# A change to a kernel

A Trainium2 kernel in raw Bass. Each change is traced through the code before it is run; then its result is given, and at the end why.

## The inputs

The reference program's inputs, by name, type and shape:

~~~text
x: float32 [32, 256, 256]
adj: bool [32, 256, 256]
L0_gnn_gamma: float32 [256]
L0_gnn_beta: float32 [256]
L0_gnn_w_qkv: float32 [1536, 256]
L0_gnn_w_out: float32 [256, 512]
L0_gnn_b_out: float32 [256]
L1_gnn_Wq: float32 [256, 256]
L1_gnn_Wk: float32 [256, 256]
L1_gnn_Wv: float32 [256, 256]
L1_gnn_Wo: float32 [256, 256]
L1_gnn_bo: float32 [256]
~~~

## The kernel

This version passes the check below. Parts that the changes do not touch are left out, as marked.

~~~python
from contextlib import ExitStack
import concourse.bass as bass
from concourse import mybir
ALU = mybir.AluOpType
ACT = mybir.ActivationFunctionType
F32 = mybir.dt.float32
F32R = mybir.dt.float32r
BF16 = mybir.dt.bfloat16
U8 = mybir.dt.uint8
P = 128
HEAD = 64
PAIR = 2 * HEAD
EPS = 1e-5
MASKED = -3.0e38
LOWEST = -3.4e38
def graph_attention(nc, x, adj, w0, wo0, w1, wo1, gamma, beta, bias0, bias1, out):
    G, N, D = x.shape
    T = N // P
    K = D // P
    assert T == 2 and K == 2
    INNER0 = w0.shape[1] // 3
    INNER1 = w1.shape[1] // 3
# ... lines 23 to 25 left out
    SCALE = HEAD ** -0.5
    STEPS = 2
    PAIRS = 3
    HEADS = 2 * PAIRS
    FIRST_TURN, LAST_TURN = -2, G + 3
    def exists(g):
        return 0 <= g < G
    def clamp(g):
        return min(max(g, 0), G)
    def pair_exists(S, q):
        n, u = divmod(S, STEPS)
        return exists(n - 2) if u and q < 2 else exists(n)
    ALL_PAIRS = [(S, q) for S in range(STEPS * FIRST_TURN, STEPS * LAST_TURN + STEPS) for q in range(PAIRS)
                 if pair_exists(S, q)]
    def pairs_to(S, q):
        return sum(1 for pair in ALL_PAIRS if pair <= (S, q))
    def heads_to(S, h):
        return 2 * pairs_to(S, h // 2) - (1 - h % 2 if pair_exists(S, h // 2) else 0)
    def parts_to(S, part):
        return sum(1 for pair in ALL_PAIRS if pair[1] in (0, 2) and pair <= (S, 2 * part))
    def latest_step(S, q):
        return max((pair[0] for pair in ALL_PAIRS if pair[1] == q and pair[0] <= S), default=None)
    JOBS = {
        ("out1", 0): (0, 0, -4), ("v0", 0): (0, 1, 0), ("v0", 1): (0, 0, 0),
        ("qk0", 3): (0, 1, 0), ("turn0", 0): (0, 0, 1), ("qk1", 0): (0, 2, -2), ("qk1", 1): (0, 3, -2),
        ("qk0", 0): (0, 4, 1),
        ("v1", 0): (1, 1, -2), ("out0", 0): (1, 0, -1),
        ("qk0", 1): (1, 1, 1), ("qk0", 2): (1, 0, 1), ("turn1", 0): (1, 2, -1),
    }
    OWN = 2
    BANKS = OWN + 3
    SPLIT = ("qk0", "qk1", "turn0", "turn1")
    def job_exists(n, j):
        return exists(n + JOBS[j][2])
    def bank_of(j):
        return JOBS[j][1]
# ... lines 62 to 71 left out
    def filled(n, j):
        return bank_jobs_before(n, j) + 1
    def drained(n, j):
        return bank_jobs_before(n, j) + job_exists(n, j)
# ... lines 76 to 81 left out
    def wait_if(eng, semaphore, count):
        if count > 0:
            eng.wait_ge(semaphore, count)
    x_d = x.rearrange("g (t p) d -> g p t d", p=P)
    adj_d = adj.rearrange("g (t p) m -> g p t m", p=P)
    out_d = out.rearrange("g (t p) d -> g p t d", p=P)
    with ExitStack() as ctx:
        def sb(name, shape, dt=F32):
            return ctx.enter_context(nc.sbuf_tensor(name, shape, dt))
        def bank(name):
            return ctx.enter_context(nc.psum_tensor(name, [P, 512], F32))
        def sem(name):
            return ctx.enter_context(nc.semaphore(name))
# ... lines 95 to 97 left out
        WEND = WO1 + PAIRS1 * D
# ... lines 99 to 114 left out
        W0_V, WO0_ALL, W1_ALL, WO1_ALL = range(4, 8)
        LATE = [W0_V, WO0_ALL, W1_ALL, WO1_ALL]
# ... lines 117 to 122 left out
        identity = sb("identity", [P, P])
# ... lines 124 to 127 left out
        bias1_rows = sb("bias1_rows", [P, T, D])
# ... lines 129 to 132 left out
        x_mid = sb("x_mid", [P, T, D])
# ... lines 134 to 138 left out
        ln_scale = sb("ln_scale", [P, 2, T])
        x_again = sb("x_again", [P, T, D])
        residual0 = sb("residual0", [P, T, D])
        residual1 = sb("residual1", [P, 3, T, D])
        y = sb("y", [P, T, D])
        adj0 = sb("adj0", [P, T, N], U8)
        adj1 = sb("adj1", [P, T, N], U8)
        mask0 = sb("mask0", [P, T, N], BF16)
        mask1 = sb("mask1", [P, T, N], BF16)
        h0T = sb("h0T", [P, K, N])
        h0T_hi = sb("h0T_hi", [P, K, N], F32R)
        h0T_lo = sb("h0T_lo", [P, K, N], F32R)
        h1T_hi = sb("h1T_hi", [P, K, N], F32R)
        h1T_lo = sb("h1T_lo", [P, K, N], F32R)
        qk0_hi = sb("qk0_hi", [P, PAIRS0, 2 * N], F32R)
# ... lines 154 to 156 left out
        values0 = sb("values0", [P, 2, T, INNER0])
        values1 = sb("values1", [P, T, INNER1])
        probs = sb("probs", [P, 2, HEADS, T, N])
        maxima = sb("maxima", [P, 2, HEADS, T])
        shift = sb("shift", [P, 2, HEADS, T])
        sums = sb("sums", [P, 2, HEADS, T])
        inverse = sb("inverse", [P, 2, HEADS, T])
# ... lines 164 to 170 left out
        jobs = [bank(f"jobs{b}") for b in range(OWN)] + head_bank[:BANKS - OWN]
# ... lines 172 to 177 left out
        adj1_loaded = sem("adj1_loaded")
        y_stored = sem("y_stored")
# ... lines 180 to 200 left out
        residual1_written = sem("residual1_written")
        mask0_written = sem("mask0_written")
        mask1_written = sem("mask1_written")
        h0T_low = sem("h0T_low")
        high_written = sem("high_written")
        job_done = [sem(f"job_done{b}") for b in range(BANKS)]
        job_drained = [sem(f"job_drained{b}") for b in range(BANKS)]
        scores_done = sem("scores_done")
        scores_taken = sem("scores_taken")
        shift_written = sem("shift_written")
        exps_written = sem("exps_written")
        inverse_written = sem("inverse_written")
        probs_written = sem("probs_written")
# ... lines 214 to 217 left out
        attn_low = sem("attn_low")
        block = ctx.enter_context(nc.Block())
        def attention_part(S, part, tile0, tile1):
            if S % STEPS:
                return tile0[:, 3, :] if part else tile1[:, :, :]
            return tile0[:, 2, :] if part else tile0[:, 0:2, :]
        def attended_part(part):
            return attended[1][:, 0:N] if part else attended[0][:, :].rearrange("p (q n) -> p q n", q=2)
        @block.sync
        def _(sp):
# ... lines 228 to 231 left out
            def one_turn(n):
# ... lines 233 to 248 left out
                if exists(n):
                    wait_if(sp, residual0_written, clamp(n))
                    sp.dma_start(x_again[:, :, :], x_d[n]).then_inc(x_again_loaded, 16)
                if exists(n - 1):
                    wait_if(sp, mask1_written, clamp(n - 1))
                    sp.dma_start(adj1[:, :, :], adj_d[n - 1]).then_inc(adj1_loaded, 16)
                if exists(n - 4):
                    sp.wait_ge(job_drained[bank_of(("out1", 0))], drained(n, ("out1", 0)))
                    sp.dma_start(out_d[n - 4], y[:, :, :]).then_inc(y_stored, 16)
            for n in range(FIRST_TURN, LAST_TURN + 1):
                one_turn(n)
            sp.wait_ge(y_stored, 16 * G)
        @block.gpsimd
        def _(pool):
# ... lines 263 to 272 left out
            def weights_low(part):
                raw, hi, lo = parts[part]
                pool.wait_ge(w_high, part + 1)
                pool.tensor_tensor(lo, raw, hi.bitcast(F32), ALU.subtract).then_inc(w_low_late, 1)
            def normalize(S, h):
                if not pair_exists(S, h // 2):
                    return
                pool.wait_ge(inverse_written, heads_to(S, h))
                head = probs[:, S % 2, h, :, :]
                pool.tensor_tensor(head, head, inverse[:, S % 2, h, :].unsqueeze(2).to_broadcast([P, T, N]),
                                   ALU.mult).then_inc(probs_written, 1)
            def scale1(g):
                if not exists(g):
                    return
                pool.wait_ge(mid_moments, g + 1)
                pool.tensor_tensor(eps_term[:, 2, :], moments[:, 2, :, 1], eps_tile[:, :], ALU.add)\
                    .then_inc(eps1_written, 1)
                pool.wait_ge(eps1_written, g + 1)
                pool.tensor_tensor(ln_scale[:, 1, :], eps_term[:, 2, :], minus_half[:, :],
                                   ALU.pow).then_inc(scale1_written, 1)
            def scale0(g):
                if not exists(g):
                    return
                pool.wait_ge(x_moments, g + 1)
                pool.tensor_tensor(eps_term[:, 0, :], moments[:, 0, :, 1], eps_tile[:, :], ALU.add)\
                    .then_inc(eps0_written, 1)
                pool.wait_ge(eps0_written, g + 1)
                pool.tensor_tensor(eps_term[:, 3, :], eps_term[:, 0, :], eps_tile[:, :], ALU.mult)\
                    .then_inc(eps_squared_written, 1)
                pool.wait_ge(eps_squared_written, g + 1)
                pool.wait_ge(relu_moments, g + 1)
                pool.tensor_tensor(eps_term[:, 1, :], eps_term[:, 3, :], moments[:, 1, :, 1],
                                   ALU.add).then_inc(var0_written, 1)
                pool.wait_ge(var0_written, g + 1)
                pool.tensor_tensor(ln_scale[:, 0, :], eps_term[:, 1, :], minus_half[:, :],
                                   ALU.pow).then_inc(scale0_written, 1)
            def add_bias0(g):
                if not exists(g):
                    return
                if g == 0:
                    pool.wait_ge(bias_loaded, 16 * 2)
                pool.wait_ge(x_again_loaded, 16 * (g + 1))
                if g > 0:
                    pool.wait_ge(job_drained[bank_of(("out0", 0))], drained(g, ("out0", 0)))
                pool.tensor_tensor(residual0[:, :, :], x_again[:, :, :], bias0_rows[:, :, :],
                                   ALU.add).then_inc(residual0_written, 1)
            def add_bias1(g):
                if not exists(g):
                    return
                pool.wait_ge(job_drained[bank_of(("out0", 0))], drained(g + 1, ("out0", 0)))
                if exists(g - 3):
                    pool.wait_ge(job_drained[bank_of(("out1", 0))], drained(g + 1, ("out1", 0)))
                pool.tensor_tensor(residual1[:, g % 3, :, :], x_mid[:, :, :], bias1_rows[:, :, :],
                                   ALU.add).then_inc(residual1_written, 1)
            for n in range(FIRST_TURN, LAST_TURN + 1):
                S = STEPS * n
                normalize(S, 0)
                normalize(S, 1)
                normalize(S, 2)
                add_bias0(n - 1)
                normalize(S, 3)
                normalize(S, 4)
                normalize(S, 5)
                add_bias1(n - 2)
                if n == FIRST_TURN + 1:
                    weights_low(W0_V)
                    weights_low(WO0_ALL)
                if n == 1:
                    weights_low(WO1_ALL)
                scale0(n + 2)
                S = STEPS * n + 1
                normalize(S, 0)
                normalize(S, 1)
                normalize(S, 2)
                scale1(n - 1)
                normalize(S, 3)
                normalize(S, 4)
                normalize(S, 5)
                if n == 0:
                    weights_low(W1_ALL)
        @block.scalar
        def _(act):
            act.dma_start(gamma_col[:, :], gamma).then_inc(gamma_beta_loaded, 16)
            act.dma_start(beta_col[:, :], beta).then_inc(gamma_beta_loaded, 16)
            def weights_high(part):
                raw, hi, _ = parts[part]
                act.wait_ge(w_loaded[part], 16 * K if part in W0_QK else 16)
                act.activation(hi, raw, ACT.Copy).then_inc(w_high, 1)
            def exps(S, h):
                if not pair_exists(S, h // 2):
                    return
                act.wait_ge(shift_written, heads_to(S, h))
                for t in range(T):
                    head = probs[:, S % 2, h, t, :]
                    last = act.activation(head, head, ACT.Exp, bias=shift[:, S % 2, h, t:t + 1], scale=SCALE,
                                          accum_out=sums[:, S % 2, h, t:t + 1])
                last.then_inc(exps_written, 1)
            def copy_turned(S, h):
                if not pair_exists(S, h // 2):
                    return
                act.wait_ge(turned_done, heads_to(S, h))
                wait_if(act, attended_done, parts_to(S - 1, 1))
                act.activation(probsT[:, h, :, :], head_bank[h][:, :].rearrange("p (t n) -> p t n", t=T),
                               ACT.Copy).then_inc(probsT_written, 1)
            def attended_high(S, part):
                if not pair_exists(S, 2 * part):
                    return
                act.wait_ge(attended_done, parts_to(S, part))
                act.activation(attention_part(S, part, attn0_hi, attn1_hi), attended_part(part),
                               ACT.Copy).then_inc(attn_high, 1)
            def job(n, j):
                name, p = j
                b = bank_of(j)
                if not job_exists(n, j):
                    return
                if name == "turn0":
                    act.wait_ge(job_drained[b], drained(n, j))
                    act.activation(h0T_hi[:, :, :], h0T[:, :, :], ACT.Copy).then_inc(high_written, 1)
                    return
                act.wait_ge(job_done[b], filled(n, j))
                if name == "qk0":
                    act.activation(qk0_hi[:, p, :], jobs[b][:, :], ACT.Copy).then_inc(high_written, 1)
                elif name == "qk1":
                    act.activation(qk1_hi[:, p, :], jobs[b][:, :], ACT.Copy).then_inc(high_written, 1)
                elif name == "turn1":
                    act.activation(h1T_hi[:, :, :], jobs[b][:, :].rearrange("p (k n) -> p k n", k=K),
                                   ACT.Relu).then_inc(high_written, 1)
                elif name == "v0":
                    act.activation(values0[:, n % 2, p, :], jobs[b][:, :], ACT.Copy).then_inc(job_drained[b], 1)
                else:
                    act.activation(values1[:, :, :], jobs[b][:, :].rearrange("p (t c) -> p t c", t=T),
                                   ACT.Copy).then_inc(job_drained[b], 1)
            for n in range(FIRST_TURN, LAST_TURN + 1):
                S = STEPS * n
# ... lines 407 to 414 left out
                exps(S, 3)
                job(n, ("v0", 0))
                exps(S, 4)
                job(n, ("v0", 1))
                exps(S, 5)
                for h in range(HEADS):
                    copy_turned(S - 1, h)
                job(n, ("qk0", 3))
                job(n, ("turn0", 0))
                if n == FIRST_TURN + 1:
                    weights_high(W0_V)
                job(n, ("qk1", 0))
                job(n, ("qk1", 1))
                job(n, ("qk0", 0))
                if n == FIRST_TURN + 1:
                    weights_high(WO0_ALL)
                S = STEPS * n + 1
                if n == 1:
                    weights_high(WO1_ALL)
                attended_high(S - 2, 0)
                attended_high(S - 2, 1)
                exps(S, 0)
                exps(S, 1)
                exps(S, 2)
                job(n, ("v1", 0))
                exps(S, 3)
                exps(S, 4)
                exps(S, 5)
                for h in range(HEADS):
                    copy_turned(S - 1, h)
                job(n, ("qk0", 1))
                job(n, ("qk0", 2))
                job(n, ("turn1", 0))
                if n == 0:
                    weights_high(W1_ALL)
        @block.vector
        def _(dve):
            def weights_low(part):
                raw, hi, lo = parts[part]
                dve.wait_ge(w_high, part + 1)
                dve.tensor_tensor(lo, raw, hi.bitcast(F32), ALU.subtract).then_inc(w_low, 1)
            def take_scores(S, heads):
# ... lines 457 to 459 left out
                    return
                k = S % 2
                wait_if(dve, turned_done, heads_to(S - 2, HEADS - 1))
                def make_shift(h):
                    dve.wait_ge(scores_taken, heads_to(S, h))
                    dve.tensor_scalar(shift[:, k, h, :], maxima[:, k, h, :], -SCALE, None, ALU.mult)\
                       .then_inc(shift_written, 1)
                for h in heads:
                    layer1 = u == 1 and h < 4
                    mask = mask1 if layer1 else mask0
                    if layer1:
                        dve.wait_ge(mask1_written, n - 1)
# ... lines 472 to 474 left out
                    for t in range(T):
                        last = dve.tensor_tensor_reduce(
                            out=probs[:, k, h, t, :], in0=head_bank[h][:, t * N:(t + 1) * N],
                            in1=mask[:, t, :], scale=1.0, scalar=LOWEST, op0=ALU.add, op1=ALU.max,
                            accum_out=maxima[:, k, h, t:t + 1])
                        if t == 0 and h != heads[0]:
                            make_shift(heads[heads.index(h) - 1])
                    last.then_inc(scores_taken, 1)
                make_shift(heads[-1])
            def invert(S, h):
                if not pair_exists(S, h // 2):
                    return
                dve.wait_ge(exps_written, heads_to(S, h))
                wait_if(dve, probs_written, heads_to(S - 2, HEADS - 1))
                dve.reciprocal(inverse[:, S % 2, h, :], sums[:, S % 2, h, :]).then_inc(inverse_written, 1)
            def attended_low(S, part):
                if not pair_exists(S, 2 * part):
                    return
                dve.wait_ge(attn_high, parts_to(S, part))
                dve.tensor_tensor(attention_part(S, part, attn0_lo, attn1_lo), attended_part(part),
                                  attention_part(S, part, attn0_hi, attn1_hi).bitcast(F32),
                                  ALU.subtract).then_inc(attn_low, 1)
# ... lines 497 to 504 left out
            def norm0_x(g):
                if not exists(g):
                    return
                wait_if(dve, scale0_written, g)
                dve.wait_ge(x_loaded, 16 * (g + 1))
                find_moments(x_in, 0, x_stats, x_moments, g)
                dve.wait_ge(x_moments, g + 1)
                for t in range(T):
                    last = dve.tensor_scalar(relu_x[:, t, :], x_in[:, t, :], moments[:, 0, t, 0:1], 0.0,
                                             ALU.subtract, ALU.max)
                last.then_inc(relu_written, 1)
            def norm0_relu(g):
                if not exists(g):
                    return
                dve.wait_ge(relu_written, g + 1)
                find_moments(relu_x, 1, relu_stats, relu_moments, g)
            def norm0_apply(g):
                if not exists(g):
                    return
                dve.wait_ge(scale0_written, g + 1)
                for t in range(T):
                    last = dve.tensor_scalar(h0[:, t, :], relu_x[:, t, :], moments[:, 1, t, 0:1],
                                             ln_scale[:, 0, t:t + 1], ALU.subtract, ALU.mult)
                last.then_inc(h0_written, 1)
            def norm1_moments(n):
                if not exists(n - 1):
                    return
                dve.wait_ge(job_drained[bank_of(("out0", 0))], drained(n, ("out0", 0)))
                find_moments(x_mid, 2, mid_stats, mid_moments, n - 1)
            def norm1_apply(g):
                if not exists(g):
                    return
                dve.wait_ge(scale1_written, g + 1)
                for t in range(T):
                    last = dve.tensor_scalar(h1[:, t, :], x_mid[:, t, :], moments[:, 2, t, 0:1],
                                             ln_scale[:, 1, t:t + 1], ALU.subtract, ALU.mult)
                last.then_inc(h1_written, 1)
            def job(n, j):
# ... lines 543 to 573 left out
                                      residual0[:, :, :], ALU.add).then_inc(job_drained[b], 1)
                elif name == "out1":
                    dve.wait_ge(job_done[b], filled(n, j))
                    dve.wait_ge(residual1_written, n - 3)
                    wait_if(dve, y_stored, 16 * clamp(n - 4))
                    dve.tensor_tensor(y[:, :, :], jobs[b][:, :].rearrange("p (t d) -> p t d", t=T),
                                      residual1[:, (n - 4) % 3, :, :], ALU.add).then_inc(job_drained[b], 1)
            def h0_low(n):
                if not exists(n + 1):
                    return
                dve.wait_ge(high_written, splits_before(n, ("turn0", 0)) + 1)
                dve.tensor_tensor(h0T_lo[:, :, :], h0T[:, :, :], h0T_hi[:, :, :].bitcast(F32),
                                  ALU.subtract).then_inc(h0T_low, 1)
            def make_mask0(g):
                if not exists(g):
                    return
                if g == 0:
                    dve.wait_ge(constants, 2)
                dve.wait_ge(adj0_loaded, 16 * (g + 1))
                dve.scalar_tensor_tensor(out=mask0[:, :, :], in0=adj0[:, :, :], scalar=-1.0, in1=off_diagonal[:, :, :],
                                         op0=ALU.add, op1=ALU.mult).then_inc(mask0_written, 1)
            def make_mask1(g):
                if not exists(g):
                    return
                dve.wait_ge(adj1_loaded, 16 * (g + 1))
                dve.tensor_scalar(mask1[:, :, :], adj1[:, :, :], -1.0, -MASKED, ALU.add, ALU.mult)\
                   .then_inc(mask1_written, 1)
            for n in range(FIRST_TURN, LAST_TURN + 1):
                S = STEPS * n
                attended_low(S - 2, 0)
                attended_low(S - 2, 1)
                take_scores(S, (0, 1, 2, 3))
                job(n, ("out1", 0))
                take_scores(S, (4, 5))
                make_mask1(n - 2)
                for h in range(HEADS):
                    invert(S, h)
                if n == FIRST_TURN + 1:
                    weights_low(0)
                job(n, ("qk0", 3))
                job(n, ("turn0", 0))
                h0_low(n)
                if n == FIRST_TURN + 1:
                    weights_low(1)
                    weights_low(2)
                job(n, ("qk1", 0))
                job(n, ("qk1", 1))
                job(n, ("qk0", 0))
                if n != FIRST_TURN + 1:
                    norm0_x(n + 2)
                    norm0_relu(n + 2)
                S = STEPS * n + 1
                attended_low(S - 2, 0)
                attended_low(S - 2, 1)
                take_scores(S, (0, 1, 2, 3, 4, 5))
                if n != FIRST_TURN + 1:
                    norm0_apply(n + 2)
                invert(S, 0)
                invert(S, 1)
                invert(S, 2)
                job(n, ("out0", 0))
                norm1_moments(n)
                invert(S, 3)
                invert(S, 4)
                invert(S, 5)
                norm1_apply(n - 1)
                make_mask0(n + 1)
                job(n, ("qk0", 1))
                job(n, ("qk0", 2))
                if n == FIRST_TURN + 1:
                    weights_low(3)
                    norm0_x(n + 2)
                    norm0_relu(n + 2)
                    norm0_apply(n + 2)
                job(n, ("turn1", 0))
        @block.tensor
        def _(pe):
            def attend(S):
                n, u = divmod(S, STEPS)
                for part, pairs in enumerate(((0, 1), (2,))):
                    if not pair_exists(S, pairs[0]):
                        continue
                    if u and part == 0:
                        pe.wait_ge(job_drained[bank_of(("v1", 0))], drained(n, ("v1", 0)))
                    else:
                        pe.wait_ge(job_drained[bank_of(("v0", 0))], drained(n, ("v0", 0)))
                        pe.wait_ge(job_drained[bank_of(("v0", 1))], drained(n, ("v0", 1)))
                    wait_if(pe, probsT_written, heads_to(S, HEADS - 1))
                    if not pair_exists(S, 2) and pair_exists(S + 1, 2):
                        pe.wait_ge(scores_taken, heads_to(S + 1, HEADS - 1))
                    wait_if(pe, attn_low, parts_to(S - 1, 1))
                    for q in pairs:
                        for t in range(T):
                            for e in range(2):
                                if u and q < 2:
                                    c = PAIR * q + HEAD * e
                                    v = values1[:, t, c:c + HEAD]
                                else:
                                    c = PAIR * (3 if u else q) + HEAD * e
                                    v = values0[:, n % 2, t, c:c + HEAD]
                                last = pe.matmul(attended[part][HEAD * e:HEAD * (e + 1), q % 2 * N:(q % 2 + 1) * N],
                                                 v, probsT[:, 2 * q + e, t, :], start=(t == 0), stop=(t == T - 1))
                    last.then_inc(attended_done, 1)
# ... lines 677 to 680 left out
            def score(S):
                n, u = divmod(S, STEPS)
                for q in range(PAIRS):
                    if not pair_exists(S, q):
                        continue
                    if u and q < 2:
                        pe.wait_ge(job_drained[bank_of(("qk1", q))], drained(n, ("qk1", q)))
                        hi, lo = qk1_hi[:, q, :], qk1_lo[:, q, :]
                    else:
                        p = 3 if u else q
                        made = n if u else n - 1
                        pe.wait_ge(job_drained[bank_of(("qk0", p))], drained(made, ("qk0", p)))
                        hi, lo = qk0_hi[:, p, :], qk0_lo[:, p, :]
# ... lines 694 to 709 left out
            def turn_probs(S):
                for h in range(HEADS):
                    q = h // 2
                    if not pair_exists(S, q):
                        continue
                    pe.wait_ge(probs_written, heads_to(S, h))
                    if pair_exists(S + 1, q):
                        pe.wait_ge(scores_taken, heads_to(S + 1, h))
                    else:
                        turned = latest_step(S - 1, q)
                        if turned is not None:
                            pe.wait_ge(probsT_written, heads_to(turned, h))
                        if q == 2:
                            wait_if(pe, attn_low, parts_to(S - 1, 1))
                        wait_job_banks(S + 1, (h,))
                    for t in range(T):
                        for c in range(T):
                            last = pe.transpose(head_bank[h][:, c * N + t * P:c * N + (t + 1) * P],
                                                probs[:, S % 2, h, t, c * P:(c + 1) * P], identity[:, :])
                    last.then_inc(turned_done, 1)
            def products(out_ap, left, right, chunks):
                (left_hi, left_lo), (right_hi, right_lo) = left, right
                for c in range(chunks):
                    for m, (a, b) in enumerate(((left_hi, right_hi), (left_hi, right_lo), (left_lo, right_hi))):
                        last = pe.matmul(out_ap, a(c), b(c), start=(c == 0 and m == 0),
                                         stop=(c == chunks - 1 and m == 2))
                return last
            def both(hi, lo, f):
                return (lambda c: f(hi, c)), (lambda c: f(lo, c))
            def job(n, j):
# ... lines 740 to 764 left out
                else:
                    if g == 0:
                        pe.wait_ge(w_low_late, LATE.index(WO1_ALL) + 1)
                    pe.wait_ge(attn_low, parts_to(STEPS * (g + 2) + 1, 0))
                wait_if(pe, job_drained[b], bank_jobs_before(n, j))
                if b >= OWN:
                    h, S = b - OWN, STEPS * n + JOBS[j][0]
# ... lines 772 to 774 left out
                    if turned != S - 1 and pair_exists(S, h // 2):
                        pe.wait_ge(scores_taken, heads_to(S, h))
                if name == "qk0":
                    h = both(h0T_hi, h0T_lo, lambda a, c: a[:, c, :])
                    for half in range(2):
                        at = half * INNER0 + p * PAIR
                        last = products(jobs[b][:, half * N:(half + 1) * N],
# ... lines 782 to 787 left out
                                        both(w1_hi, w1_lo, lambda a, c: a[:, c, at:at + PAIR]), h, K)
                elif name == "v0":
                    last = products(jobs[b][:, 0:INNER0],
                                    both(h0T_hi, h0T_lo, lambda a, c: a[:, c, p * P:(p + 1) * P]),
                                    both(w0_hi, w0_lo, lambda a, c: a[:, c, 2 * INNER0:3 * INNER0]), K)
                elif name == "v1":
                    for t in range(T):
# ... lines 795 to 811 left out
                            last = pe.transpose(jobs[b][:, k * N + t * P:k * N + (t + 1) * P],
                                                h[:, t, k * P:(k + 1) * P], identity[:, :])
                last.then_inc(job_done[b], 1)
            pe.wait_ge(constants, 1)
            for n in range(FIRST_TURN, LAST_TURN + 1):
                S = STEPS * n
                attend(S - 2)
                score(S)
                job(n, ("out1", 0))
                job(n, ("v0", 0))
                job(n, ("v0", 1))
                turn_probs(S - 1)
                job(n, ("qk0", 3))
                job(n, ("turn0", 0))
                job(n, ("qk1", 0))
                job(n, ("qk1", 1))
                job(n, ("qk0", 0))
                S = STEPS * n + 1
                attend(S - 2)
                score(S)
                job(n, ("v1", 0))
                job(n, ("out0", 0))
                turn_probs(S - 1)
                job(n, ("qk0", 1))
                job(n, ("qk0", 2))
                job(n, ("turn1", 0))
def kernel(x, adj, L0_gnn_gamma, L0_gnn_beta, L0_gnn_w_qkv, L0_gnn_w_out, L0_gnn_b_out,
           L1_gnn_Wq, L1_gnn_Wk, L1_gnn_Wv, L1_gnn_Wo, L1_gnn_bo):
    import numpy as np
    import concourse.bacc as bacc
    from concourse.bass_utils import run_bass_kernel_spmd
    x = np.ascontiguousarray(x)
    D = x.shape[-1]
    arrays = {
# ... lines 846 to 853 left out
        "bias0": np.ascontiguousarray(np.tile(np.asarray(L0_gnn_b_out), (x.shape[1] // P, 1))),
        "bias1": np.ascontiguousarray(np.tile(np.asarray(L1_gnn_bo), (x.shape[1] // P, 1))),
    }
    nc = bacc.Bacc("TRN2", target_bir_lowering=False, num_devices=1)
    args = [nc.dram_tensor(f"in_{name}", a.shape, mybir.dt.from_np(a.dtype), kind="ExternalInput").ap()
            for name, a in arrays.items()]
    args.append(nc.dram_tensor("out_x", x.shape, F32, kind="ExternalOutput").ap())
# ... lines 861 to 864 left out
~~~

## The check

Each version is built for the chip and then run in the instruction-level simulator with its race detector on. The run must end, and the outputs must be finite and agree with the reference within bounds. A version can fail by a data race, a semaphore race, a deadlock, NaN or inf, wrong values, a read of memory that it has not written, or a refusal by the build. The simulator fills memory that was never written with NaN and refuses most reads of bytes that still belong to an earlier tile.

## Change 1, to the kernel above

~~~diff
--- before.py
+++ after.py
@@ -12,7 +12,7 @@
 PAIR = 2 * HEAD
 EPS = 1e-5
 MASKED = -3.0e38
-LOWEST = -3.4e38
+HIGHEST = 3.4e38
 def graph_attention(nc, x, adj, w0, wo0, w1, wo1, gamma, beta, bias0, bias1, out):
     G, N, D = x.shape
     T = N // P
@@ -27,14 +27,15 @@
     STEPS = 2
     PAIRS = 3
     HEADS = 2 * PAIRS
-    FIRST_TURN, LAST_TURN = -2, G + 3
+    FIRST_TURN, LAST_TURN = -2, G + 2
+    WARM = (32, 24)
     def exists(g):
         return 0 <= g < G
     def clamp(g):
         return min(max(g, 0), G)
     def pair_exists(S, q):
         n, u = divmod(S, STEPS)
-        return exists(n - 2) if u and q < 2 else exists(n)
+        return exists(n - 2) if u == 0 and q < 2 else exists(n)
     ALL_PAIRS = [(S, q) for S in range(STEPS * FIRST_TURN, STEPS * LAST_TURN + STEPS) for q in range(PAIRS)
                  if pair_exists(S, q)]
     def pairs_to(S, q):
@@ -46,11 +47,10 @@
     def latest_step(S, q):
         return max((pair[0] for pair in ALL_PAIRS if pair[1] == q and pair[0] <= S), default=None)
     JOBS = {
-        ("out1", 0): (0, 0, -4), ("v0", 0): (0, 1, 0), ("v0", 1): (0, 0, 0),
-        ("qk0", 3): (0, 1, 0), ("turn0", 0): (0, 0, 1), ("qk1", 0): (0, 2, -2), ("qk1", 1): (0, 3, -2),
-        ("qk0", 0): (0, 4, 1),
-        ("v1", 0): (1, 1, -2), ("out0", 0): (1, 0, -1),
-        ("qk0", 1): (1, 1, 1), ("qk0", 2): (1, 0, 1), ("turn1", 0): (1, 2, -1),
+        ("out1", 0): (0, 0, -3), ("v0", 0): (0, 1, 0),
+        ("qk0", 1): (0, 0, 0), ("qk0", 2): (0, 1, 0), ("qk0", 3): (0, 2, 0), ("turn0", 0): (0, 3, 1),
+        ("out0", 0): (1, 0, -1), ("v0", 1): (1, 1, 0), ("v1", 0): (1, 0, -2),
+        ("turn1", 0): (1, 2, -1), ("qk0", 0): (1, 1, 1), ("qk1", 0): (1, 3, -1), ("qk1", 1): (1, 4, -1),
     }
     OWN = 2
     BANKS = OWN + 3
@@ -139,15 +139,15 @@
         ln_scale = sb("ln_scale", [P, 2, T])
         x_again = sb("x_again", [P, T, D])
         residual0 = sb("residual0", [P, T, D])
-        residual1 = sb("residual1", [P, 3, T, D])
+        residual1 = sb("residual1", [P, T, D])
         y = sb("y", [P, T, D])
         adj0 = sb("adj0", [P, T, N], U8)
         adj1 = sb("adj1", [P, T, N], U8)
         mask0 = sb("mask0", [P, T, N], BF16)
         mask1 = sb("mask1", [P, T, N], BF16)
         h0T = sb("h0T", [P, K, N])
-        h0T_hi = sb("h0T_hi", [P, K, N], F32R)
-        h0T_lo = sb("h0T_lo", [P, K, N], F32R)
+        h0T_hi = sb("h0T_hi", [P, 2, K, N], F32R)
+        h0T_lo = sb("h0T_lo", [P, 2, K, N], F32R)
         h1T_hi = sb("h1T_hi", [P, K, N], F32R)
         h1T_lo = sb("h1T_lo", [P, K, N], F32R)
         qk0_hi = sb("qk0_hi", [P, PAIRS0, 2 * N], F32R)
@@ -157,7 +157,6 @@
         values0 = sb("values0", [P, 2, T, INNER0])
         values1 = sb("values1", [P, T, INNER1])
         probs = sb("probs", [P, 2, HEADS, T, N])
-        maxima = sb("maxima", [P, 2, HEADS, T])
         shift = sb("shift", [P, 2, HEADS, T])
         sums = sb("sums", [P, 2, HEADS, T])
         inverse = sb("inverse", [P, 2, HEADS, T])
@@ -207,7 +206,6 @@
         job_drained = [sem(f"job_drained{b}") for b in range(BANKS)]
         scores_done = sem("scores_done")
         scores_taken = sem("scores_taken")
-        shift_written = sem("shift_written")
         exps_written = sem("exps_written")
         inverse_written = sem("inverse_written")
         probs_written = sem("probs_written")
@@ -219,8 +217,8 @@
         block = ctx.enter_context(nc.Block())
         def attention_part(S, part, tile0, tile1):
             if S % STEPS:
-                return tile0[:, 3, :] if part else tile1[:, :, :]
-            return tile0[:, 2, :] if part else tile0[:, 0:2, :]
+                return tile0[:, 3, :] if part else tile0[:, 1:3, :]
+            return tile0[:, 0, :] if part else tile1[:, :, :]
         def attended_part(part):
             return attended[1][:, 0:N] if part else attended[0][:, :].rearrange("p (q n) -> p q n", q=2)
         @block.sync
@@ -249,12 +247,12 @@
                 if exists(n):
                     wait_if(sp, residual0_written, clamp(n))
                     sp.dma_start(x_again[:, :, :], x_d[n]).then_inc(x_again_loaded, 16)
-                if exists(n - 1):
-                    wait_if(sp, mask1_written, clamp(n - 1))
-                    sp.dma_start(adj1[:, :, :], adj_d[n - 1]).then_inc(adj1_loaded, 16)
-                if exists(n - 4):
+                if exists(n):
+                    wait_if(sp, mask1_written, clamp(n))
+                    sp.dma_start(adj1[:, :, :], adj_d[n]).then_inc(adj1_loaded, 16)
+                if exists(n - 3):
                     sp.wait_ge(job_drained[bank_of(("out1", 0))], drained(n, ("out1", 0)))
-                    sp.dma_start(out_d[n - 4], y[:, :, :]).then_inc(y_stored, 16)
+                    sp.dma_start(out_d[n - 3], y[:, :, :]).then_inc(y_stored, 16)
             for n in range(FIRST_TURN, LAST_TURN + 1):
                 one_turn(n)
             sp.wait_ge(y_stored, 16 * G)
@@ -320,36 +318,36 @@
                 if not exists(g):
                     return
                 pool.wait_ge(job_drained[bank_of(("out0", 0))], drained(g + 1, ("out0", 0)))
-                if exists(g - 3):
-                    pool.wait_ge(job_drained[bank_of(("out1", 0))], drained(g + 1, ("out1", 0)))
-                pool.tensor_tensor(residual1[:, g % 3, :, :], x_mid[:, :, :], bias1_rows[:, :, :],
+                if exists(g - 1):
+                    pool.wait_ge(job_drained[bank_of(("out1", 0))], drained(g + 2, ("out1", 0)))
+                pool.tensor_tensor(residual1[:, :, :], x_mid[:, :, :], bias1_rows[:, :, :],
                                    ALU.add).then_inc(residual1_written, 1)
             for n in range(FIRST_TURN, LAST_TURN + 1):
                 S = STEPS * n
                 normalize(S, 0)
                 normalize(S, 1)
                 normalize(S, 2)
-                add_bias0(n - 1)
+                if n == FIRST_TURN + 1:
+                    weights_low(W0_V)
+                scale0(n + 2)
                 normalize(S, 3)
                 normalize(S, 4)
                 normalize(S, 5)
+                if n == 0:
+                    weights_low(WO0_ALL)
+                add_bias0(n - 1)
                 add_bias1(n - 2)
-                if n == FIRST_TURN + 1:
-                    weights_low(W0_V)
-                    weights_low(WO0_ALL)
-                if n == 1:
-                    weights_low(WO1_ALL)
-                scale0(n + 2)
                 S = STEPS * n + 1
                 normalize(S, 0)
                 normalize(S, 1)
+                scale1(n - 1)
                 normalize(S, 2)
-                scale1(n - 1)
                 normalize(S, 3)
                 normalize(S, 4)
                 normalize(S, 5)
                 if n == 0:
                     weights_low(W1_ALL)
+                    weights_low(WO1_ALL)
         @block.scalar
         def _(act):
             act.dma_start(gamma_col[:, :], gamma).then_inc(gamma_beta_loaded, 16)
@@ -361,10 +359,10 @@
             def exps(S, h):
                 if not pair_exists(S, h // 2):
                     return
-                act.wait_ge(shift_written, heads_to(S, h))
+                act.wait_ge(scores_taken, heads_to(S, h))
                 for t in range(T):
                     head = probs[:, S % 2, h, t, :]
-                    last = act.activation(head, head, ACT.Exp, bias=shift[:, S % 2, h, t:t + 1], scale=SCALE,
+                    last = act.activation(head, head, ACT.Exp, bias=shift[:, S % 2, h, t:t + 1], scale=-1.0,
                                           accum_out=sums[:, S % 2, h, t:t + 1])
                 last.then_inc(exps_written, 1)
             def copy_turned(S, h):
@@ -387,7 +385,7 @@
                     return
                 if name == "turn0":
                     act.wait_ge(job_drained[b], drained(n, j))
-                    act.activation(h0T_hi[:, :, :], h0T[:, :, :], ACT.Copy).then_inc(high_written, 1)
+                    act.activation(h0T_hi[:, (n + 1) % 2, :, :], h0T[:, :, :], ACT.Copy).then_inc(high_written, 1)
                     return
                 act.wait_ge(job_done[b], filled(n, j))
                 if name == "qk0":
@@ -415,38 +413,37 @@
                 exps(S, 3)
                 job(n, ("v0", 0))
                 exps(S, 4)
-                job(n, ("v0", 1))
                 exps(S, 5)
                 for h in range(HEADS):
                     copy_turned(S - 1, h)
+                job(n, ("qk0", 1))
+                job(n, ("qk0", 2))
                 job(n, ("qk0", 3))
                 job(n, ("turn0", 0))
                 if n == FIRST_TURN + 1:
                     weights_high(W0_V)
-                job(n, ("qk1", 0))
-                job(n, ("qk1", 1))
-                job(n, ("qk0", 0))
-                if n == FIRST_TURN + 1:
-                    weights_high(WO0_ALL)
                 S = STEPS * n + 1
-                if n == 1:
-                    weights_high(WO1_ALL)
                 attended_high(S - 2, 0)
                 attended_high(S - 2, 1)
                 exps(S, 0)
                 exps(S, 1)
                 exps(S, 2)
-                job(n, ("v1", 0))
                 exps(S, 3)
                 exps(S, 4)
+                job(n, ("v0", 1))
                 exps(S, 5)
+                job(n, ("v1", 0))
                 for h in range(HEADS):
                     copy_turned(S - 1, h)
-                job(n, ("qk0", 1))
-                job(n, ("qk0", 2))
                 job(n, ("turn1", 0))
+                job(n, ("qk0", 0))
+                if n == FIRST_TURN + 1:
+                    weights_high(WO0_ALL)
+                job(n, ("qk1", 0))
+                job(n, ("qk1", 1))
                 if n == 0:
                     weights_high(W1_ALL)
+                    weights_high(WO1_ALL)
         @block.vector
         def _(dve):
             def weights_low(part):
@@ -460,12 +457,8 @@
                     return
                 k = S % 2
                 wait_if(dve, turned_done, heads_to(S - 2, HEADS - 1))
-                def make_shift(h):
-                    dve.wait_ge(scores_taken, heads_to(S, h))
-                    dve.tensor_scalar(shift[:, k, h, :], maxima[:, k, h, :], -SCALE, None, ALU.mult)\
-                       .then_inc(shift_written, 1)
                 for h in heads:
-                    layer1 = u == 1 and h < 4
+                    layer1 = u == 0 and h < 4
                     mask = mask1 if layer1 else mask0
                     if layer1:
                         dve.wait_ge(mask1_written, n - 1)
@@ -475,12 +468,9 @@
                     for t in range(T):
                         last = dve.tensor_tensor_reduce(
                             out=probs[:, k, h, t, :], in0=head_bank[h][:, t * N:(t + 1) * N],
-                            in1=mask[:, t, :], scale=1.0, scalar=LOWEST, op0=ALU.add, op1=ALU.max,
-                            accum_out=maxima[:, k, h, t:t + 1])
-                        if t == 0 and h != heads[0]:
-                            make_shift(heads[heads.index(h) - 1])
+                            in1=mask[:, t, :], scale=-SCALE, scalar=HIGHEST, op0=ALU.add, op1=ALU.min,
+                            accum_out=shift[:, k, h, t:t + 1])
                     last.then_inc(scores_taken, 1)
-                make_shift(heads[-1])
             def invert(S, h):
                 if not pair_exists(S, h // 2):
                     return
@@ -574,16 +564,16 @@
                                       residual0[:, :, :], ALU.add).then_inc(job_drained[b], 1)
                 elif name == "out1":
                     dve.wait_ge(job_done[b], filled(n, j))
-                    dve.wait_ge(residual1_written, n - 3)
-                    wait_if(dve, y_stored, 16 * clamp(n - 4))
+                    dve.wait_ge(residual1_written, n - 2)
+                    wait_if(dve, y_stored, 16 * clamp(n - 3))
                     dve.tensor_tensor(y[:, :, :], jobs[b][:, :].rearrange("p (t d) -> p t d", t=T),
-                                      residual1[:, (n - 4) % 3, :, :], ALU.add).then_inc(job_drained[b], 1)
+                                      residual1[:, :, :], ALU.add).then_inc(job_drained[b], 1)
             def h0_low(n):
                 if not exists(n + 1):
                     return
                 dve.wait_ge(high_written, splits_before(n, ("turn0", 0)) + 1)
-                dve.tensor_tensor(h0T_lo[:, :, :], h0T[:, :, :], h0T_hi[:, :, :].bitcast(F32),
-                                  ALU.subtract).then_inc(h0T_low, 1)
+                dve.tensor_tensor(h0T_lo[:, (n + 1) % 2, :, :], h0T[:, :, :],
+                                  h0T_hi[:, (n + 1) % 2, :, :].bitcast(F32), ALU.subtract).then_inc(h0T_low, 1)
             def make_mask0(g):
                 if not exists(g):
                     return
@@ -595,6 +585,7 @@
             def make_mask1(g):
                 if not exists(g):
                     return
+                wait_if(dve, scores_taken, heads_to(STEPS * (g + 1), 3))
                 dve.wait_ge(adj1_loaded, 16 * (g + 1))
                 dve.tensor_scalar(mask1[:, :, :], adj1[:, :, :], -1.0, -MASKED, ALU.add, ALU.mult)\
                    .then_inc(mask1_written, 1)
@@ -605,47 +596,52 @@
                 take_scores(S, (0, 1, 2, 3))
                 job(n, ("out1", 0))
                 take_scores(S, (4, 5))
-                make_mask1(n - 2)
-                for h in range(HEADS):
-                    invert(S, h)
+                make_mask1(n - 1)
+                invert(S, 0)
+                invert(S, 1)
+                invert(S, 2)
+                if n != FIRST_TURN + 1:
+                    norm0_x(n + 2)
+                    norm0_relu(n + 2)
+                invert(S, 3)
+                invert(S, 4)
+                invert(S, 5)
+                job(n, ("qk0", 1))
+                job(n, ("qk0", 2))
+                job(n, ("qk0", 3))
                 if n == FIRST_TURN + 1:
                     weights_low(0)
-                job(n, ("qk0", 3))
                 job(n, ("turn0", 0))
                 h0_low(n)
+                S = STEPS * n + 1
+                attended_low(S - 2, 0)
+                attended_low(S - 2, 1)
+                take_scores(S, (0, 1, 2, 3))
+                invert(S, 0)
+                take_scores(S, (4, 5))
+                invert(S, 1)
+                if n != FIRST_TURN + 1:
+                    norm0_apply(n + 2)
+                job(n, ("out0", 0))
+                norm1_moments(n)
+                invert(S, 2)
+                invert(S, 3)
+                invert(S, 4)
+                norm1_apply(n - 1)
+                invert(S, 5)
+                make_mask0(n + 1)
+                job(n, ("turn1", 0))
                 if n == FIRST_TURN + 1:
                     weights_low(1)
                     weights_low(2)
-                job(n, ("qk1", 0))
-                job(n, ("qk1", 1))
                 job(n, ("qk0", 0))
-                if n != FIRST_TURN + 1:
-                    norm0_x(n + 2)
-                    norm0_relu(n + 2)
-                S = STEPS * n + 1
-                attended_low(S - 2, 0)
-                attended_low(S - 2, 1)
-                take_scores(S, (0, 1, 2, 3, 4, 5))
-                if n != FIRST_TURN + 1:
-                    norm0_apply(n + 2)
-                invert(S, 0)
-                invert(S, 1)
-                invert(S, 2)
-                job(n, ("out0", 0))
-                norm1_moments(n)
-                invert(S, 3)
-                invert(S, 4)
-                invert(S, 5)
-                norm1_apply(n - 1)
-                make_mask0(n + 1)
-                job(n, ("qk0", 1))
-                job(n, ("qk0", 2))
                 if n == FIRST_TURN + 1:
                     weights_low(3)
                     norm0_x(n + 2)
                     norm0_relu(n + 2)
                     norm0_apply(n + 2)
-                job(n, ("turn1", 0))
+                job(n, ("qk1", 0))
+                job(n, ("qk1", 1))
         @block.tensor
         def _(pe):
             def attend(S):
@@ -653,7 +649,7 @@
                 for part, pairs in enumerate(((0, 1), (2,))):
                     if not pair_exists(S, pairs[0]):
                         continue
-                    if u and part == 0:
+                    if u == 0 and part == 0:
                         pe.wait_ge(job_drained[bank_of(("v1", 0))], drained(n, ("v1", 0)))
                     else:
                         pe.wait_ge(job_drained[bank_of(("v0", 0))], drained(n, ("v0", 0)))
@@ -665,11 +661,11 @@
                     for q in pairs:
                         for t in range(T):
                             for e in range(2):
-                                if u and q < 2:
+                                if u == 0 and q < 2:
                                     c = PAIR * q + HEAD * e
                                     v = values1[:, t, c:c + HEAD]
                                 else:
-                                    c = PAIR * (3 if u else q) + HEAD * e
+                                    c = PAIR * (q + 1 if u else 0) + HEAD * e
                                     v = values0[:, n % 2, t, c:c + HEAD]
                                 last = pe.matmul(attended[part][HEAD * e:HEAD * (e + 1), q % 2 * N:(q % 2 + 1) * N],
                                                  v, probsT[:, 2 * q + e, t, :], start=(t == 0), stop=(t == T - 1))
@@ -683,11 +679,11 @@
                 for q in range(PAIRS):
                     if not pair_exists(S, q):
                         continue
-                    if u and q < 2:
-                        pe.wait_ge(job_drained[bank_of(("qk1", q))], drained(n, ("qk1", q)))
+                    if u == 0 and q < 2:
+                        pe.wait_ge(job_drained[bank_of(("qk1", q))], drained(n - 1, ("qk1", q)))
                         hi, lo = qk1_hi[:, q, :], qk1_lo[:, q, :]
                     else:
-                        p = 3 if u else q
+                        p = q + 1 if u else 0
                         made = n if u else n - 1
                         pe.wait_ge(job_drained[bank_of(("qk0", p))], drained(made, ("qk0", p)))
                         hi, lo = qk0_hi[:, p, :], qk0_lo[:, p, :]
@@ -765,7 +761,7 @@
                 else:
                     if g == 0:
                         pe.wait_ge(w_low_late, LATE.index(WO1_ALL) + 1)
-                    pe.wait_ge(attn_low, parts_to(STEPS * (g + 2) + 1, 0))
+                    pe.wait_ge(attn_low, parts_to(STEPS * (g + 2), 0))
                 wait_if(pe, job_drained[b], bank_jobs_before(n, j))
                 if b >= OWN:
                     h, S = b - OWN, STEPS * n + JOBS[j][0]
@@ -775,7 +771,7 @@
                     if turned != S - 1 and pair_exists(S, h // 2):
                         pe.wait_ge(scores_taken, heads_to(S, h))
                 if name == "qk0":
-                    h = both(h0T_hi, h0T_lo, lambda a, c: a[:, c, :])
+                    h = both(h0T_hi, h0T_lo, lambda a, c: a[:, g % 2, c, :])
                     for half in range(2):
                         at = half * INNER0 + p * PAIR
                         last = products(jobs[b][:, half * N:(half + 1) * N],
@@ -788,7 +784,7 @@
                                         both(w1_hi, w1_lo, lambda a, c: a[:, c, at:at + PAIR]), h, K)
                 elif name == "v0":
                     last = products(jobs[b][:, 0:INNER0],
-                                    both(h0T_hi, h0T_lo, lambda a, c: a[:, c, p * P:(p + 1) * P]),
+                                    both(h0T_hi, h0T_lo, lambda a, c: a[:, g % 2, c, p * P:(p + 1) * P]),
                                     both(w0_hi, w0_lo, lambda a, c: a[:, c, 2 * INNER0:3 * INNER0]), K)
                 elif name == "v1":
                     for t in range(T):
@@ -812,29 +808,35 @@
                             last = pe.transpose(jobs[b][:, k * N + t * P:k * N + (t + 1) * P],
                                                 h[:, t, k * P:(k + 1) * P], identity[:, :])
                 last.then_inc(job_done[b], 1)
+            def warm(turns):
+                for _ in range(turns):
+                    pe.transpose(jobs[BANKS - 1][:, 0:P], identity[:, :], identity[:, :])
             pe.wait_ge(constants, 1)
+            warm(WARM[0])
             for n in range(FIRST_TURN, LAST_TURN + 1):
                 S = STEPS * n
                 attend(S - 2)
                 score(S)
                 job(n, ("out1", 0))
                 job(n, ("v0", 0))
-                job(n, ("v0", 1))
                 turn_probs(S - 1)
+                job(n, ("qk0", 1))
+                job(n, ("qk0", 2))
                 job(n, ("qk0", 3))
                 job(n, ("turn0", 0))
-                job(n, ("qk1", 0))
-                job(n, ("qk1", 1))
-                job(n, ("qk0", 0))
+                if n == FIRST_TURN + 1:
+                    warm(WARM[1])
                 S = STEPS * n + 1
                 attend(S - 2)
                 score(S)
+                job(n, ("out0", 0))
+                job(n, ("v0", 1))
                 job(n, ("v1", 0))
-                job(n, ("out0", 0))
                 turn_probs(S - 1)
-                job(n, ("qk0", 1))
-                job(n, ("qk0", 2))
                 job(n, ("turn1", 0))
+                job(n, ("qk0", 0))
+                job(n, ("qk1", 0))
+                job(n, ("qk1", 1))
 def kernel(x, adj, L0_gnn_gamma, L0_gnn_beta, L0_gnn_w_qkv, L0_gnn_w_out, L0_gnn_b_out,
            L1_gnn_Wq, L1_gnn_Wk, L1_gnn_Wv, L1_gnn_Wo, L1_gnn_bo):
     import numpy as np
~~~

### Trace

1. The diff, hunk by hunk.
 - `LOWEST` becomes `HIGHEST`; `LAST_TURN` becomes `G + 2`; `WARM` is added.
 - `pair_exists` flips parity: layer 1's pairs 0 and 1 move to even steps, layer 0's pairs 1 and 2 to odd steps.
 - `JOBS` has a new order, new banks and new offsets.
 - `residual1` goes from 3 slots to 1, `h0T_hi`/`h0T_lo` from 1 to 2; `maxima` and `shift_written` go.
 - `attention_part` is re-indexed; on SP, `adj1` and the output store are re-indexed.
 - Pool: `add_bias0`, `add_bias1`, `scale0`, `scale1` and late weights move.
 - ACT: exps wait on `scores_taken`, scale -1.0; jobs and weights reordered.
 - DVE: the reduce writes `shift` directly; `make_mask1` gains a wait; order changes.
 - PE: indices, order, and `warm` into `jobs[BANKS - 1]`.

2. Space. N = 256 and D = 256, so each h0T tile grows by 2*256*4 = 2048 B, 4096 in all. `residual1` shrinks by 2*2*256*4 = 4096 B and `maxima` frees 96 B. The net is 96 B less.

3. Softmax arithmetic. The reduce has `scale=-SCALE`, `op0=ALU.add`, `op1=ALU.min`. With scale applied to the sum, it writes -(s+mask)/8. A masked entry is 3e38/8 = 3.75e37, finite and below `HIGHEST`, and the minimum is -max/8. The activation gives exp(-1*out + shift) = exp(s/8 - max/8), as before. That scale acts after the add is the natural reading; the Trainium skill does not say.

4. Does exp read `shift` too early? `last.then_inc(scores_taken, 1)` is on the t=1 reduce, and ACT waits `scores_taken, heads_to(S, h)`. The old shift maker used the same count for `maxima`, t=0 included. Reuse of `shift[:, k]` is still behind `turned_done, heads_to(S - 2, HEADS - 1)`.

5. `make_shift` also made DVE wait for its own reduces; which overwrites depended on that? mask1: `wait_if(dve, scores_taken, heads_to(STEPS * (g + 1), 3))` with g = n-1 names step 2n, its last reader. mask0: `make_mask0(n + 1)` follows `invert(S, 5)`, whose `exps_written` wait follows ACT's wait on `scores_taken` for that head. Both are ordered.

6. mask1 timing. At turn 2, S=4 scores graph 0 and waits `mask1_written, 1`; `make_mask1(0)` ran in turn 1. It waited `adj1_loaded` 16, issued in SP turn 0. SP turn 1 waits `mask1_written` 1 before the next load. The chain closes without a cycle.

7. Pair indices. S=2n, q=2 reads `qk0` p=0 made at n-1 (offset 1, graph n). S=2n+1 reads p=1,2,3 made at n. Even q<2 reads `qk1` made at n-1 with offset -1, graph n-2, matching `exists(n - 2)`. Value columns are 0 and `PAIR * (q + 1)`; `attention_part` uses slots 0, 1:3 and 3. All agree.

8. h0T slots. At turn n `turn0` fills slot (n+1)%2. Late reader `v0` 1 uses graph n, slot n%2; `qk0` 0 uses graph n+1. Graph n-1's last read of the overwritten slot is `v0` 1 in turn n-1, earlier on PE than the `turn0` transpose. ACT waits for that job's drain, and matmuls complete in program order, as the Trainium skill states for TensorE. The unseen part of PE `job` holds the `h0T_low` wait, so it cannot be quoted.

9. values1: `v1` for graph n-2 is drained in turn n; `attend(2n)` reads it in turn n+1 step 0, before that turn's `v1`. ACT overwrites only after `job_done`. Ordered.

10. residual1 with one slot. `add_bias1(g)` at turn g+2 waits `out1` `drained(g + 2, ...)`, which is graph g-1. `out1` at turn g+3 waits `residual1_written` g+1. For g = G-1 the write is in turn G+1 and the read in G+2, the last turn. The store is `out_d[n - 3]`, so G outputs leave.

11. Job order. Split jobs on ACT and DVE run qk0 1,2,3, turn0, turn1, qk0 0, qk1 0, qk1 1, the order of `JOBS`; PE agrees. `splits_before` and the bank counters are partly unseen. Bank 0 runs out1, qk0 1, out0, v1; bank 1 v0 0, qk0 2, v0 1, qk0 0. PE's wait on `job_drained[b]` separates each fill, so increments from ACT and DVE in one bank are serial.

12. Deadlock at the middle. Step 0: DVE `norm0_x` sits between invert 2 and 3, Pool `scale0` between normalize 2 and 3. Step 1: DVE reaches `out0` and `norm1_moments` after invert 1; Pool `scale1` stands after normalize 1. PE's `out0` and `v0` 1 need attended lows and drained banks, not this step's exps. ACT's `v0` 1 before `exps(S, 5)` is thus reachable. `residual0` for `out0` comes at the end of Pool step 0, needing only step-0 inverses. No cycle appears.

13. Deadlock at the start. In turn -1 Pool does `weights_low(W0_V)`, then `scale0(1)`, met by DVE's late `norm0_x(1)`, which needs neither late weights nor `scale0(1)`. ACT raises `w_high` in order 4, 5, then 6, 7 at n=0; Pool lowers 4, 5, 6, 7. `qk1` for graph 0 first runs in turn 1, after that. The WO1 load is in unseen SP lines; nothing printed ties it to a later ACT wait.

14. Moved `norm0_x`: does it overwrite `relu_x` while `norm0_apply` still reads it? In turn 0, apply(1) precedes it on DVE. The write follows `dve.wait_ge(x_moments, g + 1)`, a count raised by a later DVE instruction; VectorE's queue is strict FIFO, so the read is over.

15. Warm transposes target `head_bank[2]`. They read `identity` after `constants` 1. The first real user is score(1), later on PE. `WARM[1]` falls in turn -1, where no job in bank 4 exists. No other engine reads the bank then.

16. Tail. `attend(2G + 2)` occurs at step 2G+4, turn G+2. Its `attn_low, parts_to(S - 1, 1)` wait counts existing parts, and `out1` waits for `parts_to(STEPS * (g + 2), 0)`, the part just made. Pair 0 runs at steps 1, 3, 4, ...; the gap at 2 takes `turn_probs`' else branch, which calls `wait_job_banks`, generic but partly unseen.

17. Weighing. No printed fault remains. The riskiest new access is the single `residual1` slot, closed by `drained(g + 2, ("out1", 0))`; next is the mask1 overwrite, closed by its added wait. Residual risk lies in unseen waits under the new schedule. The forecast is a pass.

Verdict before the run: it passes the check (chance of passing: 79 in 100).

### Result

The version passed the check. It also gave the right result on a Trainium2 chip.

## Why change 1 passed

A near version failed with a data race:

~~~text
RaceCondition: Single-core race (core 0)
WRITE(mask1) without proper synchronization with prior op READ(mask1) which is DVE instruction #181, but this WRITE is only synchronized with DVE instructions through #168.
Prior Instruction I-5335 : DVE TENSOR_TENSOR_REDUCE_ADD_MIN wait:S[scores_done]>=10 out=[dt.float32@probs_set+1536:[[6144, 128], [1, 256]], dt.float32@shift_set+6:[[24, 128], [1, 1]]] in=[dt.float32@head3_set:[[512, 128], [1, 256]], dt.bfloat16@mask1_set:[[512, 128], [1, 256]], 340000000000000000000000000000000000000, -0.125] isa_opcode=174 verify=True op_name=TENSOR_TENSOR_REDUCE_ADD_MIN rd1_en=True subdim=0 shape=CustomDveShape.TTSS imm2=0.0 row=1 perf_max=0 stateful=False 
[cut]
~~~

From that version to this one:

~~~diff
--- before.py
+++ after.py
@@ -586,4 +586,5 @@
                 if not exists(g):
                     return
+                wait_if(dve, scores_taken, heads_to(STEPS * (g + 1), 3))
                 dve.wait_ge(adj1_loaded, 16 * (g + 1))
                 dve.tensor_scalar(mask1[:, :, :], adj1[:, :, :], -1.0, -MASKED, ALU.add, ALU.mult)\
~~~

The place most easily broken is the rewrite of mask1. Its last readers for a graph are the layer-1 reduces of heads 0 to 3 at an even step, and `make_mask1(n - 1)` now follows `take_scores(S, (4, 5))` on the same engine. In the old kernel `make_shift` made DVE wait on `scores_taken` once per head, which proved the reads finished, and the odd step's inverts, with their `exps_written` waits, also stood between the reads and the rewrite. The change removes the `make_shift` wait and moves the reads to the even step, where the inverts come after the rewrite. In its place stands `wait_if(dve, scores_taken, heads_to(STEPS * (g + 1), 3))`: with g = n-1 it names head 3 of step 2n, the last reader of the old mask.

The near version lacks only that line. Its message names a WRITE(mask1) against DVE instruction #181, a `TENSOR_TENSOR_REDUCE_ADD_MIN` on `head3_set` reading `mask1_set`, with DVE synchronized only through #168. That is head 3's t = 0 reduce. `adj1_loaded` orders the load, not the reads.

The rule comes from the message: DVE's own program order is not accepted as synchronization for a write after a read. The Vector page says the next op that is not held may start earlier, and measures a stale same-engine read after write; it does not measure this write after read. Whether the near version would go wrong on a chip is not run.

The trace in hindsight. The forecast was right. Step 5 decided it: it asked what the removed `make_shift` waits had protected and closed mask1 with the added wait, the line the near version lacks.

Step 14 is not contradicted by the message: it rests on a wait for `x_moments`, a count raised by a later DVE instruction, not on queue order alone, and the message itself counts synchronization "through #168", up to an instruction number. The line that raises `x_moments` is in `find_moments`, whose lines are left out.

Step 12 is too strong where it says that `residual0` needs only step-0 inverses: on Pool `scale0(n + 2)` stands before `add_bias0` and waits for moments, and `add_bias0` itself waits for `x_again_loaded` and the earlier `out0` drain. Its conclusion, no cycle, held.

Steps 8, 11, 13 and 16 rested partly on left-out lines. Step 3 took the scale's placement as a guess; the passing result settles that for these inputs, and settles the open doubts about the counters and the early and tail turns in the simulator. The correct chip run shows the values, not every ordering.

To carry over. When a change fuses away a Vector instruction together with its semaphore wait, list each buffer that the wait also guarded for later rewrites on that engine, and find a completion wait that replaces it.
